# A change to a kernel

A Trainium2 kernel in raw Bass. Each change is traced through the code before it is run; then its result is given, and at the end why.

## The inputs

The reference program's inputs, by name, type and shape:

~~~text
x: float32 [128, 128, 256]
ctx_1024: float32 [128, 128, 256]
L0_xattn_ln1_g: float32 [256]
L0_xattn_ln1_b: float32 [256]
L0_xattn_ln2_g: float32 [256]
L0_xattn_ln2_b: float32 [256]
L0_xattn_ln3_g: float32 [256]
L0_xattn_ln3_b: float32 [256]
L0_xattn_a1_wq: float32 [256, 256]
L0_xattn_a1_wk: float32 [256, 256]
L0_xattn_a1_wv: float32 [256, 256]
L0_xattn_a1_wo: float32 [256, 256]
L0_xattn_a1_bo: float32 [256]
L0_xattn_a2_wq: float32 [256, 256]
L0_xattn_a2_wk: float32 [256, 256]
L0_xattn_a2_wv: float32 [256, 256]
L0_xattn_a2_wo: float32 [256, 256]
L0_xattn_a2_bo: float32 [256]
L0_xattn_ff_w1: float32 [256, 2048]
L0_xattn_ff_b1: float32 [2048]
L0_xattn_ff_w2: float32 [1024, 256]
L0_xattn_ff_b2: float32 [256]
L0_xattn_d_q1: float32 [1]
L0_xattn_d_k1: float32 [1]
L0_xattn_d_v1: float32 [1]
L0_xattn_d_w1: float32 [1]
L0_xattn_d_q2: float32 [1]
L0_xattn_d_k2: float32 [1]
L0_xattn_d_v2: float32 [1]
L0_xattn_d_w2: float32 [1]
~~~

## The kernel

This version passes the check below. Parts that the changes do not touch are left out, as marked.

~~~python
from contextlib import ExitStack
import concourse.bass as bass
from concourse import mybir
F32, F32R, BF16, F16 = mybir.dt.float32, mybir.dt.float32r, mybir.dt.bfloat16, mybir.dt.float16
I8, U8, U16, I32 = mybir.dt.int8, mybir.dt.uint8, mybir.dt.uint16, mybir.dt.int32
ALU = mybir.AluOpType
ACT = mybir.ActivationFunctionType
AX = mybir.AxisListType
P = 128
NB, D, H = 128, 256, 16
DH = D // H
C = D // P
GS = 4
TOK = GS * P
NG = NB // GS
FF = 4 * D
FB = FF // P
# ... lines 18 to 22 left out
JOBS = [
    [("ctxT", 0), ("ctxT", 1), ("down", 1)],
    [("k2", 0), ("wo2", 2)],
    [("k2", 1), ("v2", 0)],
    [("v2", 1), ("wo2", 3)],
    [("ln2T", 0), ("ln2T", 1), ("down", 2)],
    [("q2", 0), ("q2", 1), ("wo1", 0)],
    [("ln3T", 0), ("ln3T", 1), ("down", 3)],
    [("wo1", 1), ("gate", 0), ("gate", 1), ("gate", 2), ("gate", 3)],
    [("up", 0), ("up", 1), ("ln1T", 0), ("ln1T", 1)],
    [("wo1", 2), ("up", 2), ("up", 3)],
    [("q1", 0), ("q1", 1)],
    [("wo1", 3), ("gate", 4), ("gate", 5), ("gate", 6), ("gate", 7)],
    [("up", 4), ("up", 5), ("k1", 0)],
    [("k1", 1), ("up", 6)],
    [("up", 7), ("v1", 0), ("wo2", 0)],
    [("v1", 1), ("wo2", 1), ("down", 0)],
# ... lines 40 to 42 left out
SLOT = {job: n for n, job in enumerate(job for step in JOBS for job in step)}
def group_of(kind, arg):
    if kind in ("ln1T", "q1", "k1", "v1"):
        return 1
    if kind == "wo1":
        return 0
    if kind in ("ctxT", "k2", "v2", "ln2T", "q2"):
        return -1
    if kind == "wo2":
# ... lines 52 to 55 left out
class Iteration:
    def __init__(self, i, like):
        self.i, self.like = i, like
        self.jobs = {}
        for step in JOBS:
            for kind, arg in step:
                if 0 <= like + group_of(kind, arg) < NG:
                    self.jobs[kind, arg] = len(self.jobs)
    def has(self, offset):
        return 0 <= self.like + offset < NG
    def step_jobs(self, t):
        return [j for j in JOBS[t] if j in self.jobs]
    def jobs_before(self):
        first = min(self.like, FIRST_FULL)
        before = sum(len(Iteration(k, k).jobs) for k in range(-1, first))
        if self.like <= FIRST_FULL:
            return before
        full = len(Iteration(FIRST_FULL, FIRST_FULL).jobs)
        if self.like < NG - 1:
            return (self.i - FIRST_FULL) * full + before
        return (NG - 1 - FIRST_FULL) * full + before + sum(len(Iteration(k, k).jobs) for k in range(NG - 1, self.like))
    def job(self, kind, arg):
        return self.jobs_before() + self.jobs[kind, arg]
    def bank(self, kind, arg):
        return SLOT[kind, arg] % NL
    def uses(self, b):
        return sum(self.bank(*j) == b for j in self.jobs)
    def turn_of(self, kind, arg):
        return sum(self.bank(*j) == self.bank(kind, arg) for j in self.jobs if self.jobs[j] < self.jobs[kind, arg])
    def has_duo(self, t):
        return self.has(0) if t < STEPS // 2 else self.has(-1)
    def duo(self, t):
        if self.like == 0:
            return t
        if self.like == NG:
            return STEPS * (NG - 1) + t
        return self.i * STEPS + (t - STEPS // 2)
    def earlier(self):
        return Iteration(self.i - 1, self.like - 1)
    def ahead(self, t):
        return (self, t) if t < STEPS else (Iteration(self.i + 1, self.like + 1), t - STEPS)
    def back(self, t):
        return (self, t) if t >= 0 else (self.earlier(), t + STEPS)
def build(nc, a, out):
    ctx = ExitStack()
    with ctx:
        def sb(name, shape, dt):
            return ctx.enter_context(nc.sbuf_tensor(name, shape, dt))
        def sem(name):
            return ctx.enter_context(nc.semaphore(name))
        def split(name, shape):
            return sb(name + "_hi", shape, F32R), sb(name + "_lo", shape, F32R)
        W = {k: split(k, [P, C, D]) for k in ("q1", "k1", "v1", "q2", "k2", "v2")}
        W["w1"] = split("w1", [P, C, 2 * FF])
        WO = {k: sb(k, [P, C, D], F32) for k in ("wo1", "wo2")}
        W2 = sb("w2", [P, FB, D], F32)
        ln_g = sb("ln_g", [P, 3, C], F32)
        ln_b = sb("ln_b", [P, 3, C], F32)
        delta = sb("delta", [P, 8], F32)
        inv_delta = sb("inv_delta", [P, 8], F32)
        row_scale = sb("row_scale", [P, 6, C], F32)
        out_scale = sb("out_scale", [P, 2], F32)
        score_scale = sb("score_scale", [P, 2], F32)
        bias_row = sb("bias_row", [P, 3, D], F32)
        v1_bias = sb("v1_bias", [P, D], F32)
        qk_bias = sb("qk_bias", [P, 3, C], F32)
        ff_bias = sb("ff_bias", [P, 2 * FB], F32)
# ... lines 123 to 125 left out
        xin = sb("xin", [P, GS, D], F32)
        xr = sb("xr", [P, GS, D], F32)
        xa = sb("xa", [P, GS, D], F32)
        xb2 = sb("xb2", [P, GS, D], F32)
        x2 = sb("x2", [P, GS, D], F32)
        xb3 = sb("xb3", [P, GS, D], F32)
        h2 = sb("h2", [P, GS, D], F32)
        h3 = sb("h3", [P, GS, D], F32)
# ... lines 134 to 142 left out
        v8 = sb("v8", [P, 2, D], I8)
        qb = [sb(f"qb{s}", [P, C, TOK], BF16) for s in (1, 2)]
        km = [sb(f"km{s}", [P, C, 2, TOK], BF16) for s in (1, 2)]
        vp = [sb(f"vp{s}", [P, GS, 2, H // 2, 32], BF16) for s in (1, 2)]
        o = sb("o", [P, 2, C, P], F32)
        gelu = sb("gelu", [P, 4, TOK], F32)
        y = sb("y", [P, FB, TOK], F32)
        ex = sb("ex", [P, 2, 1024], F32)
        negmax = sb("negmax", [P, 2, 8], F32)
        shift = sb("shift", [P, 2, 8], F32)
        total = sb("total", [P, 2, 8], F32)
        inv_total = sb("inv_total", [P, 2, 8], F32)
        pn = sb("pn", [P, 2, 1024], U16)
        pt = sb("pt", [P, 2, 8, P], F16)
# ... lines 157 to 164 stand in the diff
        scores_done = sem("scores_done"); pv_done = sem("pv_done")
        max_done = sem("max_done"); shift_done = sem("shift_done"); exp_done = sem("exp_done")
        total_done = sem("total_done"); inv_done = sem("inv_done"); norm_done = sem("norm_done")
        pt_in = [sem(f"pt_in{r}") for r in range(2)]; o_done = sem("o_done")
        hi_done = {k: sem(f"{k}_hi") for k in ("ctxT", "ln1T", "ln2T", "ln3T")}
        bn_done = [sem(f"bn_done{s}") for s in (1, 2, 3)]
        mv_done = [sem(f"mv_done{s}") for s in (1, 2, 3)]
        eps_done = [sem(f"eps_done{s}") for s in (1, 2, 3)]
        rstd_done = [sem(f"rstd_done{s}") for s in (1, 2, 3)]
        norm_x = [sem(f"norm_x{s}") for s in (1, 2, 3)]
        qk_cast = [sem(f"qk_cast{s}") for s in (1, 2)]
        v_cast = [sem(f"v_cast{s}") for s in (1, 2)]
        xb1_done = sem("xb1_done"); xb2_done = sem("xb2_done")
        xb3_done = sem("xb3_done")
        w2_in = sem("w2_in")
        pool_waited = sem("pool_waited"); dve_waited = sem("dve_waited"); sp_waited = sem("sp_waited")
        x_v = a["x"].rearrange("(g b) s d -> g s b d", b=GS)
        ctx_v = a["ctx_1024"].rearrange("(g b) s d -> g s b d", b=GS)
        out_v = out.rearrange("(g b) s d -> g s b d", b=GS)
        def of_group(view, g):
            if isinstance(g, int):
                return view[g]
            return view[bass.ds(g, 1)].rearrange("o s b d -> (o s) b d")
        def wait(eng, s, value):
            if not isinstance(value, int) or value > 0:
                eng.wait_ge(s, value)
        def run(eng, body):
            for i in range(-1, FIRST_FULL):
                body(Iteration(i, i))
            with eng.Fori(FIRST_FULL, NG - 1) as i:
                body(Iteration(i, LOOP))
            for i in range(NG - 1, NG + 3):
                body(Iteration(i, i))
        def used_before(it, b):
            first = min(it.like, FIRST_FULL)
            before = sum(Iteration(k, k).uses(b) for k in range(-1, first))
            if it.like <= FIRST_FULL:
                return before
            full = Iteration(FIRST_FULL, FIRST_FULL).uses(b)
            if it.like < NG - 1:
                return (it.i - FIRST_FULL) * full + before
            return (NG - 1 - FIRST_FULL) * full + before + sum(Iteration(k, k).uses(b) for k in range(NG - 1, it.like))
        def wait_emptied(eng, it, kind, arg):
            b = it.bank(kind, arg)
            eng.wait_ge(emptied[b], used_before(it, b) + it.turn_of(kind, arg) + 1)
        def wait_bank(eng, it, kind, arg):
            b = it.bank(kind, arg)
            wait(eng, emptied[b], used_before(it, b) + it.turn_of(kind, arg))
        def wait_all_before(eng, it):
            for b in range(NL):
                wait(eng, emptied[b], used_before(it, b))
        def wait_x2(eng, it):
            wait_emptied(eng, it, "wo2", 3)
            if it.bank("wo2", 2) != it.bank("wo2", 3):
                wait_emptied(eng, it, "wo2", 2)
        def unit(it, t):
            if it.like == 0:
                return t // 2
            if it.like == NG:
                return (STEPS * (NG - 1) + t) // 2
            return it.i * (STEPS // 2) + (t - STEPS // 2) // 2
        def wo_unit(it, kind, s):
            if kind == "wo1":
                return it, 2 * s
            return (it, 8 + 2 * s) if s < 2 else (it.earlier(), 8 + 2 * s)
# ... lines 230 to 261 stand in the diff
                sp.sem_inc(sp_waited, 1)
                wait_emptied(sp, it, "down", 2 * s + 1)
                sp.sem_inc(sp_waited, 1)
                sp.dma_start(of_group(out_v, g)[:, 2 * s:2 * s + 2, :], xb3[:, 2 * s:2 * s + 2, :]).then_inc(out_done, 16)
            def turn(it, t):
                n, r = it.duo(t), t % 2
                sp.wait_ge(norm_done, n + 1)
                sp.sem_inc(sp_waited, 1)
                wait(sp, pv_done, n - 1)
                sp.sem_inc(sp_waited, 1)
                sp.dma_start_transpose(pt[:, r, :, :], pn[:, r, :].bitcast(F16)).then_inc(pt_in[r], 16)
            def body(it):
                i = it.i
                for t in range(STEPS):
# ... lines 276 to 282 stand in the diff
                    if t == 3 and it.has(-3):
                        store(it, i - 3, 0)
                    if t == 8 and it.has(-3):
                        store(it, i - 3, 1)
                    if t == 10 and it.has(0):
                        wait(sp, job_done, it.job("ln1T", 1) + 1 if it.has(1) else it.job("ctxT", 1) + 1)
                        sp.sem_inc(sp_waited, 1)
                        sp.dma_start(xin[:, :, :], of_group(ctx_v, i)).then_inc(ctx_in, 16)
                    if t == 13 and it.has(1):
                        if it.has(0):
                            wait_emptied(sp, it, "wo1", 3)
                            sp.sem_inc(sp_waited, 1)
                            wait_emptied(sp, it, "wo1", 2)
                        sp.sem_inc(sp_waited, 1)
                        sp.dma_start(xr[:, :, :], of_group(x_v, i + 1)).then_inc(xr_in, 16)
            run(sp, body)
# ... lines 299 to 331 stand in the diff
                last.then_inc(job_done, 1)
            def three_passes(dst, w, h, blocks, start_free=True):
                n = 0
                for c in range(blocks):
                    for x, y in ((0, 0), (0, 1), (1, 0)):
                        last = pe.matmul(dst, w(x, c), h(y, c), start=n == 0, stop=n == 3 * blocks - 1)
                        n += 1
                return last
            def feature_job(it, kind, arg, w, m, h):
                three_passes(L[it.bank(kind, arg)][:, :], lambda x, c: W[w][x][:, c, m * P:(m + 1) * P],
                             lambda y, c: h[y][:, c, :], C).then_inc(job_done, 1)
            def token_job(it, kind, arg, w, h, blocks):
                for s in range(2):
                    tok = slice((2 * arg + s) * P, (2 * arg + s + 1) * P)
                    last = three_passes(L[it.bank(kind, arg)][:, s * D:(s + 1) * D], lambda x, c: h[x][:, c, tok],
                                        lambda y, c: W[w][y][:, c, :], blocks)
                last.then_inc(job_done, 1)
            def whole_job(it, kind, arg, h, w, blocks):
                dst = L[it.bank(kind, arg)][:, 0:D]
                for c in range(blocks):
                    last = pe.matmul(dst, h(c), w(c), start=c == 0, stop=c == blocks - 1)
                last.then_inc(job_done, 1)
# ... lines 354 to 358 left out
            def job(it, kind, arg):
                i = it.i
                wait_bank(pe, it, kind, arg)
                if kind == "ctxT":
                    pe.wait_ge(ctx_in, (i - 1) * 16 + 16)
                    transposes(it, kind, arg, xin)
                elif kind == "ln1T":
                    pe.wait_ge(norm_x[0], i + 2)
                    transposes(it, kind, arg, xin)
                elif kind == "ln2T":
                    pe.wait_ge(norm_x[1], i)
                    transposes(it, kind, arg, h2)
                elif kind == "ln3T":
                    pe.wait_ge(norm_x[2], i - 1)
                    transposes(it, kind, arg, h3)
                elif kind in ("q1", "k1", "q2", "k2"):
                    wait_transposed(it, kind, arg, {"q1": "ln1T", "k1": "ln1T", "q2": "ln2T", "k2": "ctxT"}[kind])
                    feature_job(it, kind, arg, kind, arg, hq)
                elif kind in ("v1", "v2"):
                    wait_transposed(it, kind, arg, {"v1": "ln1T", "v2": "ctxT"}[kind])
                    token_job(it, kind, arg, kind, hq, C)
                elif kind in ("gate", "up"):
                    wait_transposed(it, kind, arg, "ln3T")
                    feature_job(it, kind, arg, "w1", arg + (FB if kind == "gate" else 0), hf)
                elif kind == "down":
                    if arg == 0:
                        wait_emptied(pe, it, "up", FB - 2)
                        wait_emptied(pe, it, "up", FB - 1)
                    tok = slice(arg * P, (arg + 1) * P)
                    whole_job(it, kind, arg, lambda c: y[:, c, tok], lambda c: W2[:, c, :], FB)
                else:
                    src, step = wo_unit(it, kind, arg)
                    pe.wait_ge(o_done, unit(src, step) + 1)
                    r = (step // 2) % 2
                    whole_job(it, kind, arg, lambda c: o[:, r, c, :], lambda c: WO[kind][:, c, :], C)
            def scores(it, t):
                n, att, s, hf_ = it.duo(t), t // 8, t // 2 % GS, t % 2
                wait(pe, exp_done, (n - 1) * 2)
                pe.wait_ge(qk_cast[att], (it.i - att + 1) * 4)
                for q in range(2):
                    p = 2 * hf_ + q
                    rows = slice(32 * p, 32 * p + 32)
                    for c in range(C):
                        last = pe.matmul(S[:, p, c * 256:(c + 1) * 256].rearrange("p (h k) -> p h k", h=2),
                                         qb[att][rows, c, s * P:(s + 1) * P], km[att][rows, c, :, s * P:(s + 1) * P],
                                         start=True, stop=True)
                last.then_inc(scores_done, 1)
            def pv(it, t):
                n, att, s, hf_, r = it.duo(t), t // 8, t // 2 % GS, t % 2, t % 2
                if hf_ == 0:
                    wait(pe, o_done, unit(it, t))
                    pe.wait_ge(v_cast[att], (it.i - att + 1) * 2)
                pe.wait_ge(pt_in[r], (unit(it, t) + 1) * 16)
                for q in range(2):
                    p = 2 * hf_ + q
                    for c in range(C):
                        for par in range(2):
                            last = pe.matmul(O[32 * p:32 * p + 32, c * P:(c + 1) * P],
                                             vp[att][:, s, par, 4 * c + p, :], pt[:, r, 4 * q + 2 * c + par, :],
# ... lines 418 to 423 stand in the diff
                        scores(f, ft)
                    b, bt = it.back(t - 2)
                    jobs = it.step_jobs(t)
                    head = 0 if t % 2 == 0 and jobs and jobs[0][0][:2] == "wo" else 1
                    for j in jobs[:head]:
                        job(it, *j)
                    tail = 3 if jobs and jobs[0][0].endswith("T") else 2
                    for j in jobs[head:tail]:
                        job(it, *j)
                    f, ft = it.ahead(t + 2)
                    if t % 2 == 0 and f.has_duo(ft):
# ... lines 435 to 447 stand in the diff
                n, r, att = it.duo(t), t % 2, t // 8
                if q == 0:
                    act.wait_ge(shift_done, n + 1)
                    wait(act, norm_done, n - 1)
                for h in range(4 * q, 4 * q + 4):
                    kw = {"accum_out": total[:, r, h:h + 1]} if q >= 2 - ACT_SUMS[t] else {}
                    last = act.activation(ex[:, r, h * P:(h + 1) * P], S[:, 2 * r + q, (h % 4) * P:(h % 4 + 1) * P],
                                          ACT.Exp, bias=shift[:, r, h:h + 1], scale=scale_reg[att], **kw)
                last.then_inc(exp_done, 1)
            def o_out(it, t):
                act.wait_ge(pv_done, it.duo(t) + 1)
                act.activation(o[:, t // 2 % 2, :, :].rearrange("p c n -> p (c n)"), O[:, 0:C * P],
                               ACT.Copy, scale=2.0 ** 24).then_inc(o_done, 1)
            def job(it, kind, arg):
                i, bank = it.i, it.bank(kind, arg)
                if kind in ("ctxT", "ln1T", "ln2T", "ln3T"):
                    act.wait_ge(job_done, it.job(kind, arg) + 1)
                    dst = hf_hi if kind == "ln3T" else hq_hi
                    act.activation(dst[:, arg, :], L[bank][:, :], ACT.Copy).then_inc(hi_done[kind], 1)
                elif kind in ("q1", "k1", "q2", "k2"):
# ... lines 468 to 471 left out
                    wait(act, qk_cast[st], g * 4 + k - 1)
                    col = {"q1": 0, "k1": 1, "q2": 2}.get(kind)
                    bias = 0.0 if col is None else qk_bias[:, col, arg:arg + 1]
                    act.activation(q8[:, st, k % 2, :], L[bank][:, :], ACT.Identity, bias=bias).then_inc(emptied[bank], 1)
                elif kind == "gate":
                    act.wait_ge(job_done, it.job(kind, arg) + 1)
                    act.activation(gelu[:, arg % 4, :], L[bank][:, :], ACT.Gelu,
                                   bias=ff_bias[:, FB + arg:FB + arg + 1]).then_inc(emptied[bank], 1)
            def ln_norm(st, dst, x, g):
                act.wait_ge(rstd_done[st], g + 1)
                for s in range(GS):
                    last = act.activation(dst[:, s, :], x[:, s, :], ACT.Identity, scale=rstd[:, st, s:s + 1],
                                          bias=offset[:, st, s:s + 1])
                last.then_inc(norm_x[st], 1)
            def layer_norms(it, t):
                i = it.i
                if t == 2 and it.has(-1):
                    ln_norm(1, h2, xa, i - 1)
                if t == 5 and it.has(-2):
                    ln_norm(2, h3, x2, i - 2)
                if t == 6 and it.has(1):
                    ln_norm(0, xin, xin, i + 1)
# ... lines 494 to 508 left out
                    layer_norms(it, t)
            run(act, body)
        @block.vector
        def _(dve):
            done = [0]
            def chain(ins):
                ins.then_inc(const_done, 1)
                done[0] += 1
                dve.wait_ge(const_done, done[0])
            chain(dve.memset(half_parity[:, 0:1], 0.0))
            chain(dve.memset(half_parity[:, 1:2], 1.0))
            for p in range(4):
                chain(dve.memset(half_parity[32 * p:32 * p + DH, 0:1], 1.0))
                chain(dve.memset(half_parity[32 * p:32 * p + DH, 1:2], 0.0))
# ... lines 523 to 531 stand in the diff
            for n, d in ((4, 5), (5, 6)):
                chain(dve.tensor_copy(row_scale[:, n, :], inv_delta[:, d:d + 1].to_broadcast([P, C])))
            for s in range(2):
# ... lines 535 to 542 stand in the diff
                    last = dve.tensor_scalar(src[:, c], src[:, c], col, None, ALU.mult)
                if scale:
# ... lines 545 to 579 stand in the diff
                n, r = it.duo(t), t % 2
                dve.wait_ge(scores_done, n + 1)
                wait(dve, exp_done, (n - 1) * 2)
                dve.tensor_reduce(negmax[:, r, :], heads(S[:, 2 * r:2 * r + 2, :].rearrange("p a n -> p (a n)")), AX.X, ALU.max,
                                  negate=True).then_inc(max_done, 1)
            def max_shift(it, t):
                n, r = it.duo(t), t % 2
                dve.wait_ge(max_done, n + 1)
                dve.tensor_scalar(shift[:, r, :], negmax[:, r, :], score_scale[:, t // 8:t // 8 + 1], None,
                                  ALU.mult).then_inc(shift_done, 1)
            def total_count(it, t):
                made = [k for k in range(STEPS) if ACT_SUMS[k] < 2]
                done = len([k for k in made if k <= t])
                half = len([k for k in made if k < STEPS // 2])
                if it.like == 0:
                    return done
                return it.i * len(made) - (len(made) - half) + done - (half if it.like == NG else 0)
            def row_sum(it, t):
# ... lines 598 to 600 left out
                if m:
                    dve.tensor_reduce(total[:, r, 0:m], heads(ex[:, r, 0:m * P]), AX.X, ALU.add).then_inc(total_done, 1)
            def sum_inverse(it, t):
# ... lines 604 to 606 left out
                wait(dve, norm_done, n - 1)
                dve.reciprocal(inv_total[:, r, :], total[:, r, :]).then_inc(inv_done, 1)
            def cast(it, kind, arg):
# ... lines 610 to 613 left out
                src = q8[:, st, k % 2, :]
                if kind[0] == "q":
                    dve.tensor_copy(qb[st][:, arg, :], src).then_inc(qk_cast[st], 1)
                else:
                    dve.tensor_scalar(km[st][:, arg, 0, :], src, half_parity[:, 0:1], None, ALU.mult)
                    dve.tensor_scalar(km[st][:, arg, 1, :], src, half_parity[:, 1:2], None,
                                      ALU.mult).then_inc(qk_cast[st], 1)
            def job(it, kind, arg):
                i, bank = it.i, it.bank(kind, arg)
                g = i + group_of(kind, arg)
                if kind in ("ctxT", "ln1T", "ln2T", "ln3T"):
                    dve.wait_ge(job_done, it.job(kind, arg) + 1)
                    dve.wait_ge(hi_done[kind], g * C + arg + 1)
                    hi, lo = (hf_hi, hf_lo) if kind == "ln3T" else (hq_hi, hq_lo)
                    dve.tensor_tensor(lo[:, arg, :], L[bank][:, :], hi[:, arg, :].bitcast(F32),
                                      ALU.subtract).then_inc(emptied[bank], 1)
                elif kind in ("v1", "v2"):
                    st = int(kind[1]) - 1
                    dve.wait_ge(job_done, it.job(kind, arg) + 1)
                    wait(dve, v_cast[0], v_casts(it, st, arg, 0))
                    wait(dve, v_cast[1], v_casts(it, st, arg, 1))
                    src = L[bank][:, :].rearrange("p (s n) -> p s n", s=2)
                    if st == 0:
                        dve.tensor_tensor(v8[:, :, :], src, v1_bias[:, :].unsqueeze(1).to_broadcast([P, 2, D]),
                                          ALU.add).then_inc(emptied[bank], 1)
                    else:
                        dve.tensor_copy(v8[:, :, :], src).then_inc(emptied[bank], 1)
                    wait_emptied(dve, it, kind, arg)
                    last_products(it, st)
                    for par in range(2):
                        v_in = v8[:, :, :].rearrange("p s (a h d) -> p s a h d", h=2, d=DH)[:, :, :, par, :]
                        v_out = vp[st][:, 2 * arg:2 * arg + 2, par, :, par * DH:(par + 1) * DH]
                        last = dve.tensor_copy(v_out, v_in)
                    last.then_inc(v_cast[st], 1)
                elif kind == "wo1":
                    dve.wait_ge(job_done, it.job(kind, arg) + 1)
                    dve.wait_ge(xb1_done, g + 1)
                    if arg == 0 and it.has(-1):
                        dve.wait_ge(xb2_done, i)
                    dve.tensor_tensor(xa[:, arg, :], L[bank][:, 0:D], xr[:, arg, :], ALU.add).then_inc(emptied[bank], 1)
                elif kind == "wo2":
                    dve.wait_ge(job_done, it.job(kind, arg) + 1)
                    dve.wait_ge(xb2_done, g + 1)
                    if arg == 0 and it.has(-2):
                        dve.wait_ge(xb3_done, i - 1)
                    dve.tensor_tensor(x2[:, arg, :], L[bank][:, 0:D], xb2[:, arg, :], ALU.add).then_inc(emptied[bank], 1)
                elif kind == "up":
                    dve.wait_ge(job_done, it.job(kind, arg) + 1)
                    wait_emptied(dve, it, "gate", arg)
                    dve.scalar_tensor_tensor(out=y[:, arg, :], in0=L[bank][:, :], scalar=ff_bias[:, arg:arg + 1],
                                             in1=gelu[:, arg % 4, :], op0=ALU.add, op1=ALU.mult).then_inc(emptied[bank], 1)
                elif kind == "down":
                    dve.wait_ge(job_done, it.job(kind, arg) + 1)
                    dve.wait_ge(xb3_done, g + 1)
                    dve.tensor_tensor(xb3[:, arg, :], L[bank][:, 0:D], xb3[:, arg, :], ALU.add).then_inc(emptied[bank], 1)
            def v_casts(it, st, arg, other):
                if other == st:
                    return (it.i + (1 if st == 0 else -1)) * 2 + arg
                if st == 0:
                    return it.i * 2 if it.has(-1) else 0
                return (it.i + 1) * 2 if it.has(0) else NG * 2
            def last_scores(it, st):
                if st == 0 and it.has(0):
                    dve.wait_ge(scores_done, it.duo(7) + 1)
                if st == 1 and it.earlier().has(-1):
                    dve.wait_ge(scores_done, it.earlier().duo(15) + 1)
            def last_products(it, st):
                if st == 0 and it.has(0):
                    dve.wait_ge(pv_done, it.duo(7) + 1)
                if st == 1 and it.earlier().has(-1):
                    dve.wait_ge(pv_done, it.earlier().duo(15) + 1)
            def ln_stats(it, st, x, g):
                for s in range(GS):
                    last = dve.bn_stats(bn[:, st, s, :], x[:, s, :])
                last.then_inc(bn_done[st], 1)
                dve.wait_ge(bn_done[st], g + 1)
                dve.sem_inc(dve_waited, 1)
                for s in range(GS):
                    last = dve.bn_aggr(mv[:, st, s, :], bn[:, st, s, :])
                last.then_inc(mv_done[st], 1)
            def late(it, t, kind, arg):
                jobs = it.step_jobs(t)
                n = len(jobs)
                while n > 0 and jobs[n - 1][0] in ("wo1", "wo2", "down") and jobs[n - 1] != ("wo2", 3):
                    n -= 1
                return (kind, arg) in jobs[n:]
            def layer_norms(it, t):
                i = it.i
                if t == 0 and it.has(-1):
                    wait_all_before(dve, it)
                    ln_stats(it, 1, xa, i - 1)
# ... lines 705 to 713 stand in the diff
                    if b1.has_duo(t1):
                        row_sum(b1, t1)
                    for j in b1.step_jobs(t1):
                        if late(b1, t1, *j):
                            job(b1, *j)
                    if b1.has_duo(t1):
                        sum_inverse(b1, t1)
                    f, ft = it.ahead(t + 1)
                    if f.has_duo(ft):
                        row_max(f, ft)
                    jobs = [j for j in it.step_jobs(t) if not late(it, t, *j)]
                    turns = 2 if jobs and jobs[0][0].endswith("T") else 0
                    if t % 2 and jobs and jobs[0][0] == "wo1":
                        turns = 1
                    for j in jobs[:turns]:
                        job(it, *j)
                    if f.has_duo(ft):
                        max_shift(f, ft)
                    for kind, arg in b1.step_jobs(t1):
                        if kind in ("q1", "k1", "q2", "k2"):
                            cast(b1, kind, arg)
# ... lines 735 to 740 stand in the diff
            pool.memset(ident_f[:, :], 0.0).then_inc(const_pool, 1)
# ... lines 742 to 748 stand in the diff
                wait(pool, pt_in[r], unit(it, t) * 16)
                pool.sem_inc(pool_waited, 1)
                low = pn[:, r, :].bitcast(U8).rearrange("p (h k b) -> p h k b", k=P, b=2)
                for h in range(8):
                    last = pool.tensor_scalar(low[:, h, :, 0], ex[:, r, h * P:(h + 1) * P],
                                              inv_total[:, r, h:h + 1], inv_delta[:, 4 * att + 3:4 * att + 4],
                                              ALU.mult, ALU.mult)
                last.then_inc(norm_done, 1)
            def ln_rstd(it, st, g):
                pool.wait_ge(mv_done[st], g + 1)
                wait(pool, norm_x[st], g)
                pool.sem_inc(pool_waited, 1)
                pool.tensor_scalar(neg_mean[:, st, :], mv[:, st, :, 0], -1.0, None, ALU.mult)
                pool.tensor_scalar(var_eps[:, st, :], mv[:, st, :, 1], EPS, None, ALU.add).then_inc(eps_done[st], 1)
# ... lines 763 to 765 left out
                pool.tensor_tensor(offset[:, st, :], neg_mean[:, st, :], rstd[:, st, :], ALU.mult).then_inc(rstd_done[st], 1)
            def with_bias(dst, src, n):
                return pool.tensor_tensor(dst[:, :, :], src[:, :, :], bias_row[:, n, :].unsqueeze(1).to_broadcast([P, GS, D]),
                                          ALU.add)
            def body(it):
                i = it.i
                for t in range(STEPS):
# ... lines 773 to 775 left out
                    if t == 1 and it.has(-1):
                        ln_rstd(it, 1, i - 1)
                    if t == 4 and it.has(-2):
                        ln_rstd(it, 2, i - 2)
                    if t == 4 and it.has(-1):
                        wait_all_before(pool, it)
                        if it.has(-2):
                            wait_x2(pool, it)
                        with_bias(xb2, xa, 1).then_inc(xb2_done, 1)
                    if t == 5 and it.has(1):
                        ln_rstd(it, 0, i + 1)
                    if t == 12 and it.has(-2):
# ... lines 788 to 790 left out
                    if t == 15 and it.has(1):
# ... lines 792 to 794 left out
_INS = ["x", "ctx_1024", "ln1_g", "ln1_b", "ln2_g", "ln2_b", "ln3_g", "ln3_b", "a1_wq", "a1_wk", "a1_wv", "a1_wo", "a1_bo",
        "a2_wq", "a2_wk", "a2_wv", "a2_wo", "a2_bo", "ff_w1", "ff_b1", "ff_w2", "ff_b2",
        "d_q1", "d_k1", "d_v1", "d_w1", "d_q2", "d_k2", "d_v2", "d_w2"]
def kernel(**inputs):
# ... lines 799 to 808 left out
    out = nc.dram_tensor("out", (NB, P, D), F32, kind="ExternalOutput").ap()
    build(nc, aps, out)
    return run_bass_kernel_spmd(nc, [arrays], core_ids=[0]).results[0]["out"]
~~~

## The check

Each version is built for the chip and then run in the instruction-level simulator with its race detector on. The run must end, and the outputs must be finite and agree with the reference within bounds. A version can fail by a data race, a semaphore race, a deadlock, NaN or inf, wrong values, a read of memory that it has not written, or a refusal by the build. The simulator fills memory that was never written with NaN and refuses most reads of bytes that still belong to an earlier tile.

## Change 1, to the kernel above

~~~diff
--- before.py
+++ after.py
@@ -157,8 +157,8 @@
         S = ctx.enter_context(nc.psum_tensor("S", [P, 4, 512], F32))
         O = ctx.enter_context(nc.psum_tensor("O", [P, 512], F32))
         L = [ctx.enter_context(nc.psum_tensor(f"L{b}", [P, 512], F32)) for b in range(NL)]
-        par_in = sem("par_in"); w_in = sem("w_in"); const_done = sem("const_done"); const_pool = sem("const_pool")
-        par_done = sem("par_done"); w_raw_used = sem("w_raw_used"); w_step = sem("w_step")
+        par_in = sem("par_in"); w_in = [sem(f"w_in{n}") for n in range(3)]; const_done = sem("const_done"); const_pool = sem("const_pool")
+        par_done = sem("par_done"); raw_done = sem("raw_done"); raw_read = sem("raw_read"); w_split = sem("w_split")
         x_in = sem("x_in"); ctx_in = sem("ctx_in"); xr_in = sem("xr_in"); out_done = sem("out_done")
         job_done = sem("job_done")
         emptied = [sem(f"emptied{b}") for b in range(NL)]
@@ -230,32 +230,26 @@
         def cast_order(kind, arg):
             return {"q1": 0, "k1": 2, "k2": 0, "q2": 2}[kind] + arg
         block = ctx.enter_context(nc.Block())
-        stage = ex[:, :, :].rearrange("p r n -> p (r n)")
+        stage = [ex[:, :, :].rearrange("p r n -> p (r n)"), gelu[:, :, :].rearrange("p r n -> p (r n)"),
+                 y[:, 0:4, :].rearrange("p r n -> p (r n)"), y[:, 4:8, :].rearrange("p r n -> p (r n)")]
+        bias_wide = h3[:, 0, 0:C * P].rearrange("p (c n) -> p c n", c=C)
+        PROJ = [("q1", "k1", "v1", "wo1"), ("q2", "k2", "v2", "wo2")]
         w_dram = {
             "q1": "a1_wq", "k1": "a1_wk", "v1": "a1_wv", "wo1": "a1_wo",
             "q2": "a2_wq", "k2": "a2_wk", "v2": "a2_wv", "wo2": "a2_wo",
         }
-        PIECES = [["q1", "k1", "v1", "wo1"], ["q2", "k2", "v2", "wo2"], ["w1", 0], ["w1", 1]]
         @block.sync
         def _(sp):
             sp.sem_inc(out_done, 16)
-            with nc.allow_non_contiguous_dma(reason="small parameters, once"):
-                for s in range(3):
-                    sp.dma_start(ln_g[:, s, :], a[f"ln{s + 1}_g"].rearrange("(c p) -> p c", p=P)).then_inc(par_in, 16)
-                    sp.dma_start(ln_b[:, s, :], a[f"ln{s + 1}_b"].rearrange("(c p) -> p c", p=P)).then_inc(par_in, 16)
-                for n, k in enumerate(("q1", "k1", "v1", "w1", "q2", "k2", "v2", "w2")):
-                    sp.dma_start(delta[:, n:n + 1], a[f"d_{k}"].rearrange("(o n) -> o n", o=1).to_broadcast([P, 1])).then_inc(par_in, 16)
-                for n, k in enumerate(("a1_bo", "a2_bo", "ff_b2")):
-                    sp.dma_start(bias_row[:, n, :], a[k].rearrange("(o n) -> o n", o=1).to_broadcast([P, D])).then_inc(par_in, 16)
-                sp.dma_start(ff_bias[:, :], a["ff_b1"].rearrange("(m p) -> p m", p=P)).then_inc(par_in, 16)
-            for n, piece in enumerate(PIECES):
-                wait(sp, w_step, n)
-                if piece[0] == "w1":
-                    sp.dma_start(stage, a["ff_w1"][piece[1] * P:(piece[1] + 1) * P, :]).then_inc(w_in, 64)
-                else:
-                    for j, k in enumerate(piece):
-                        sp.dma_start(stage[:, j * C * D:(j + 1) * C * D].rearrange("p (c n) -> p c n", c=C),
-                                     a[w_dram[k]].rearrange("(c p) n -> p c n", p=P)).then_inc(w_in, 16)
+            def load_proj(n):
+                for j, k in enumerate(PROJ[n]):
+                    sp.dma_start(stage[n][:, j * C * D:(j + 1) * C * D].rearrange("p (c n) -> p c n", c=C),
+                                 a[w_dram[k]].rearrange("(c p) n -> p c n", p=P)).then_inc(w_in[n], 16)
+            load_proj(0)
+            sp.dma_start(xin[:, :, :], of_group(x_v, 0)).then_inc(x_in, 16)
+            for c in range(C):
+                sp.dma_start(stage[2 + c], a["ff_w1"][c * P:(c + 1) * P, :]).then_inc(w_in[2], 16)
+            load_proj(1)
             sp.dma_start(W2[:, :, :], a["ff_w2"].rearrange("(f p) n -> p f n", p=P)).then_inc(w2_in, 16)
             def store(it, g, s):
                 wait_emptied(sp, it.earlier() if s == 0 else it, "down", 2 * s)
@@ -276,7 +270,7 @@
                     b, bt = it.back(t - 2)
                     if b.has_duo(bt):
                         turn(b, bt)
-                    if t == 1 and it.has(1):
+                    if t == 1 and it.has(1) and it.has(0):
                         wait(sp, job_done, it.job("ctxT", 1) + 1 if it.has(-1) else it.jobs_before())
                         sp.sem_inc(sp_waited, 1)
                         sp.dma_start(xin[:, :, :], of_group(x_v, i + 1)).then_inc(x_in, 16)
@@ -299,33 +293,32 @@
             sp.wait_ge(out_done, NG * 2 * 16 + 16)
         @block.tensor
         def _(pe):
-            bias_wide = gelu[:, 0, 0:C * P].rearrange("p (c n) -> p c n", c=C)
+            def raw_bias(dst, src, m, col, blocks):
+                for c in range(blocks):
+                    last = pe.matmul(dst, src[:, c * D + m * P:c * D + (m + 1) * P], col(c), start=c == 0, stop=c == blocks - 1)
+                return last
             pe.wait_ge(par_done, 1)
-            for n, piece in enumerate(PIECES):
-                pe.wait_ge(w_in, 64 * (n + 1))
-                if piece[0] == "q1":
-                    for j in range(2):
-                        for m in range(C):
-                            for c in range(C):
-                                pe.matmul(L[0][:, j * C + m:j * C + m + 1],
-                                          stage[:, (j * C + c) * D + m * P:(j * C + c) * D + (m + 1) * P],
-                                          ln_b[:, 0, c:c + 1], start=c == 0, stop=c == C - 1)
-                    for c in range(C):
-                        last = pe.matmul(L[1][:, 0:D], bias_wide[:, c, :], stage[:, (2 * C + c) * D:(2 * C + c + 1) * D],
-                                         start=c == 0, stop=c == C - 1)
-                elif piece[0] == "q2":
+            pe.wait_ge(w_in[0], 64)
+            for j in range(2):
+                for m in range(C):
+                    raw_bias(L[0][:, j * C + m:j * C + m + 1], stage[0][:, j * C * D:(j + 1) * C * D], m,
+                             lambda c: ln_b[:, 0, c:c + 1], C)
+            for c in range(C):
+                last = pe.matmul(L[1][:, 0:D], bias_wide[:, c, :], stage[0][:, (2 * C + c) * D:(2 * C + c + 1) * D],
+                                 start=c == 0, stop=c == C - 1)
+            last.then_inc(raw_done, 1)
+            pe.wait_ge(const_pool, 2)
+            def raw_products(it, t):
+                wait(pe, emptied[t], used_before(it, t))
+                if t < C:
+                    pe.wait_ge(w_in[2], C * 16)
+                    for m in range(2 * FB):
+                        last = raw_bias(L[t][:, m:m + 1], stage[2 + t], m, lambda c: ln_b[:, 2, t:t + 1], 1)
+                else:
+                    pe.wait_ge(w_in[1], 64)
                     for m in range(C):
-                        for c in range(C):
-                            last = pe.matmul(L[0][:, 2 * C + m:2 * C + m + 1], stage[:, c * D + m * P:c * D + (m + 1) * P],
-                                             ln_b[:, 1, c:c + 1], start=c == 0, stop=c == C - 1)
-                elif piece[0] == "w1":
-                    c = piece[1]
-                    for m in range(2 * FB):
-                        last = pe.matmul(O[:, c * 2 * FB + m:c * 2 * FB + m + 1], stage[:, m * P:(m + 1) * P],
-                                         ln_b[:, 2, c:c + 1], start=True, stop=True)
-                last.then_inc(w_raw_used, 1)
-            pe.wait_ge(w_step, len(PIECES))
-            pe.wait_ge(w2_in, 16)
+                        last = raw_bias(L[t][:, m:m + 1], stage[1], m, lambda c: ln_b[:, 1, c:c + 1], C)
+                last.then_inc(raw_done, 1)
             def transposes(it, kind, c, src):
                 for s in range(GS):
                     last = pe.transpose(L[it.bank(kind, c)][:, s * P:(s + 1) * P], src[:, s, c * P:(c + 1) * P], ident_f[:, :])
@@ -418,6 +411,12 @@
                                              start=par == 0, stop=par == 1, skip_group_check=True)
                 last.then_inc(pv_done, 1)
             def body(it):
+                if it.like == -1:
+                    pe.wait_ge(w_split, 1)
+                if it.like == 1:
+                    pe.wait_ge(w_split, 2)
+                if it.like == 2:
+                    pe.wait_ge(w2_in, 16)
                 for t in range(STEPS):
                     f, ft = it.ahead(t + 1)
                     if t % 2 == 0 and f.has_duo(ft):
@@ -435,13 +434,26 @@
                         scores(f, ft)
                     for j in jobs[tail:]:
                         job(it, *j)
+                    if it.like == 0 and t < 3:
+                        raw_products(it, t)
+                    if it.like == 0 and t == 3:
+                        pe.wait_ge(raw_read, 1)
                     if b.has_duo(bt):
                         pv(b, bt)
             run(pe, body)
         @block.scalar
         def _(act):
             scale_reg = [act.alloc_register(f"score_scale{s}") for s in (1, 2)]
-            act.wait_ge(par_done, 1)
+            with nc.allow_non_contiguous_dma(reason="small parameters, once"):
+                for s in range(3):
+                    act.dma_start(ln_g[:, s, :], a[f"ln{s + 1}_g"].rearrange("(c p) -> p c", p=P)).then_inc(par_in, 16)
+                    act.dma_start(ln_b[:, s, :], a[f"ln{s + 1}_b"].rearrange("(c p) -> p c", p=P)).then_inc(par_in, 16)
+                for n, k in enumerate(("q1", "k1", "v1", "w1", "q2", "k2", "v2", "w2")):
+                    act.dma_start(delta[:, n:n + 1], a[f"d_{k}"].rearrange("(o n) -> o n", o=1).to_broadcast([P, 1])).then_inc(par_in, 16)
+                for n, k in enumerate(("a1_bo", "a2_bo", "ff_b2")):
+                    act.dma_start(bias_row[:, n, :], a[k].rearrange("(o n) -> o n", o=1).to_broadcast([P, D])).then_inc(par_in, 16)
+                act.dma_start(ff_bias[:, :], a["ff_b1"].rearrange("(m p) -> p m", p=P)).then_inc(par_in, 16)
+            act.wait_ge(par_done, 2)
             for s in range(2):
                 act.reg_load(scale_reg[s], score_scale[0:1, s:s + 1].bitcast(I32))
             def exps(it, t, q):
@@ -523,9 +535,11 @@
             chain(dve.memset(minus_half[:, :], -0.5))
             for s in range(2):
                 chain(dve.memset(vp[s][:, :, :, :, :], 0.0))
+            dve.memset(pn[:, :, :], 0).then_inc(const_done, 1)
+            done[0] += 1
             dve.wait_ge(par_in, 16 * 18)
-            bias_wide = gelu[:, 0, 0:C * P].rearrange("p (c n) -> p c n", c=C)
-            chain(dve.tensor_copy(bias_wide, ln_b[:, 0, :].unsqueeze(2).to_broadcast([P, C, P])))
+            dve.wait_ge(const_done, done[0])
+            dve.tensor_copy(bias_wide, ln_b[:, 0, :].unsqueeze(2).to_broadcast([P, C, P])).then_inc(par_done, 1)
             chain(dve.reciprocal(inv_delta[:, :], delta[:, :]))
             for n, (stg, d) in enumerate(((0, 0), (0, 1), (0, 2), (1, 4))):
                 chain(dve.tensor_scalar(row_scale[:, n, :], ln_g[:, stg, :], inv_delta[:, d:d + 1], None, ALU.mult))
@@ -535,8 +549,7 @@
                 chain(dve.tensor_tensor(out_scale[:, s:s + 1], delta[:, 4 * s + 3:4 * s + 4], delta[:, 4 * s + 2:4 * s + 3], ALU.mult))
                 chain(dve.tensor_scalar(score_scale[:, s:s + 1], delta[:, 4 * s:4 * s + 1], delta[:, 4 * s + 1:4 * s + 2], SCALE,
                                         ALU.mult, ALU.mult))
-            dve.wait_ge(const_pool, 2)
-            dve.memset(pn[:, :, :], 0).then_inc(par_done, 1)
+            dve.sem_inc(par_done, 1)
             def split_weight(name, src, sel, scale):
                 hi, lo = W[name]
                 for c, col in scale:
@@ -545,35 +558,40 @@
                     chain(last)
                 chain(dve.tensor_copy(sel(hi), src))
                 return dve.tensor_tensor(sel(lo), src, sel(hi).bitcast(F32), ALU.subtract)
-            used = 0
-            for n, piece in enumerate(PIECES):
-                dve.wait_ge(w_in, 64 * (n + 1))
-                used += 1
-                dve.wait_ge(w_raw_used, used)
-                if n == 0:
-                    chain(dve.tensor_scalar(v1_bias[:, :], L[1][:, 0:D], inv_delta[:, 2:3], None, ALU.mult))
-                    for j in range(2):
-                        chain(dve.tensor_scalar(qk_bias[:, j, :], L[0][:, j * C:(j + 1) * C], inv_delta[:, j:j + 1], None, ALU.mult))
-                if n == 1:
-                    chain(dve.tensor_scalar(qk_bias[:, 2, :], L[0][:, 2 * C:3 * C], inv_delta[:, 4:5], None, ALU.mult))
-                if n == 3:
+            def split_proj(n, j):
+                k = PROJ[n][j]
+                src = stage[n][:, j * C * D:(j + 1) * C * D].rearrange("p (c n) -> p c n", c=C)
+                if k[0] == "w":
+                    return dve.tensor_scalar(WO[k][:, :, :], src, out_scale[:, n:n + 1], None, ALU.mult)
+                rs = ("q1", "k1", "v1", "q2", "k2", "v2").index(k)
+                return split_weight(k, src, lambda x: x[:, :, :], [(c, row_scale[:, rs, c:c + 1]) for c in range(C)])
+            def split_first():
+                dve.wait_ge(raw_done, 1)
+                chain(dve.tensor_scalar(v1_bias[:, :], L[1][:, 0:D], inv_delta[:, 2:3], None, ALU.mult))
+                for j in range(2):
+                    chain(dve.tensor_scalar(qk_bias[:, j, :], L[0][:, j * C:(j + 1) * C], inv_delta[:, j:j + 1], None, ALU.mult))
+                for j in range(4):
+                    last = split_proj(0, j)
+                last.then_inc(w_split, 1)
+            def split_rest(t):
+                if t == 3:
+                    dve.wait_ge(raw_done, 1 + 3)
                     for c in range(C):
-                        chain(dve.tensor_tensor(ff_bias[:, :], O[:, c * 2 * FB:(c + 1) * 2 * FB], ff_bias[:, :], ALU.add))
-                if piece[0] == "w1":
-                    c = piece[1]
-                    last = split_weight("w1", stage.rearrange("p (c n) -> p c n", c=1), lambda x: x[:, c:c + 1, :],
-                                 [(0, ln_g[:, 2, c:c + 1])])
-                else:
-                    for j, k in enumerate(piece):
-                        src = stage[:, j * C * D:(j + 1) * C * D].rearrange("p (c n) -> p c n", c=C)
-                        if k[0] == "w":
-                            last = dve.tensor_scalar(WO[k][:, :, :], src, out_scale[:, n:n + 1], None, ALU.mult)
-                        else:
-                            rs = ("q1", "k1", "v1", "q2", "k2", "v2").index(k)
-                            cols = [(c, row_scale[:, rs, c:c + 1]) for c in range(C)]
-                            last = split_weight(k, src, lambda x: x[:, :, :], cols)
-                last.then_inc(w_step, 1)
-                dve.wait_ge(w_step, n + 1)
+                        chain(dve.tensor_tensor(ff_bias[:, :], L[c][:, 0:2 * FB], ff_bias[:, :], ALU.add))
+                    dve.tensor_scalar(qk_bias[:, 2, :], L[2][:, 0:C], inv_delta[:, 4:5], None, ALU.mult).then_inc(raw_read, 1)
+                if 3 <= t < 9:
+                    c, n = (t - 3) // 3, (t - 3) % 3
+                    hi, lo = W["w1"]
+                    if n == 0:
+                        chain(dve.tensor_scalar(stage[2 + c], stage[2 + c], ln_g[:, 2, c:c + 1], None, ALU.mult))
+                    elif n == 1:
+                        chain(dve.tensor_copy(hi[:, c, :], stage[2 + c]))
+                    else:
+                        dve.tensor_tensor(lo[:, c, :], stage[2 + c], hi[:, c, :].bitcast(F32), ALU.subtract)
+                if 9 <= t < 13:
+                    last = split_proj(1, t - 9)
+                    if t == 12:
+                        last.then_inc(w_split, 1)
             def heads(ap):
                 return ap.rearrange("p (h k) -> p h k", k=P)
             def row_max(it, t):
@@ -705,9 +723,11 @@
                 if t == 3 and it.has(-2):
                     wait_x2(dve, it)
                     ln_stats(it, 2, x2, i - 2)
-                if t == 4 and it.has(1):
+                if t == 4 and it.has(1) and it.has(0):
                     dve.wait_ge(x_in, (i + 2) * 16)
                     ln_stats(it, 0, xin, i + 1)
+                if it.like == 0:
+                    split_rest(t)
             def body(it):
                 for t in range(STEPS):
                     b1, t1 = it.back(t - 1)
@@ -735,6 +755,9 @@
                     for j in jobs[turns:]:
                         job(it, *j)
                     layer_norms(it, t)
+            dve.wait_ge(x_in, 16)
+            ln_stats(Iteration(-1, -1), 0, xin, 0)
+            split_first()
             run(dve, body)
         @block.gpsimd
         def _(pool):
@@ -742,7 +765,7 @@
             pool.wait_ge(const_pool, 1)
             pool.affine_select(out=ident_f[:, :], in_=ident_f[:, :], compare_op=ALU.not_equal, fill=1.0, base=0,
                                pattern=[[-1, P]], channel_multiplier=1).then_inc(const_pool, 1)
-            pool.wait_ge(par_done, 1)
+            pool.wait_ge(par_done, 2)
             def normalise(it, t):
                 n, r, att = it.duo(t), t % 2, t // 8
                 pool.wait_ge(inv_done, n + 1)
~~~

### Trace

1. The diff, in order.
   - Semaphores: `w_in` becomes three; `raw_done`, `raw_read` and `w_split` replace `w_raw_used` and `w_step`.
   - `stage` becomes four views: `ex`, `gelu`, `y[:, 0:4]`, `y[:, 4:8]`. `bias_wide` moves to `h3`.
   - SP issues all weight loads and the first `xin` load with no waits between them.
   - SP, body: the `xin` load at t == 1 now also needs `it.has(0)`.
   - PE: the first bias products stay in the prologue. The rest move to `raw_products` at like 0, t = 0..2, into L[0], L[1], L[2].
   - PE: waits on `w_split`, `w2_in` and `raw_read` are placed in the body.
   - ACT issues the parameter DMAs. ACT and Pool wait for `par_done` 2.
   - DVE: `par_done` is incremented twice. Splitting becomes `split_first` and `split_rest(t)`.
   - DVE: the first `ln_stats` moves ahead of `run`.

2. Shapes. `ex` is 2*1024 = 2048 columns, `gelu` 4*512 = 2048, and each half of `y` 4*512 = 2048. A projection set needs 4*C*D = 2048, and one row block of `ff_w1` needs 2*FF = 2048. `raw_bias` with m = 15 and c = 0 reads columns 1920:2048, inside the view. `h3[:, 0, 0:256]` holds `bias_wide` exactly. No tensor is added. The products keep f32 SBUF operands and PSUM outputs, which suits TensorE.

3. Parameters. The ACT DMAs number 6 + 8 + 3 + 1 = 18, and DVE waits `par_in` for 16*18, the full total. The `memset` of `pn` increments `const_done`, `done[0]` rises with it, and DVE waits for it before going on. Can PE's `wait_ge(par_done, 1)` be met by the wrong increment? The first comes from the `tensor_copy` into `bias_wide`. The second is a `sem_inc`, a sequencer operation, but every `chain` before it waited for a later DVE instruction on a strict FIFO engine. The order is fixed. ACT and Pool wait for 2, which covers `score_scale`, `inv_delta`, `bias_row` and `pn`.

4. The identity. DVE's old wait for `const_pool` 2 covered PE indirectly. PE now has `pe.wait_ge(const_pool, 2)` itself, before any transpose. DVE does not read `ident_f` in the printed lines.

5. Weight DMAs. `w_in[0]` receives four times 16, waited as 64. `w_in[2]` receives two times 16, waited as C * 16 = 32. `w_in[1]` is waited as 64. Each wait takes the full total of its semaphore, so the Trainium skill's warning (DMA Bandwidth & Descriptors) about partial counts from DMAs sharing a semaphore is respected. DVE no longer waits on `w_in`, but `raw_done` comes from PE instructions issued after those waits, so the landed data is ordered through PE.

6. First set. PE writes L[0] and L[1] and increments `raw_done` to 1. DVE waits for 1, reads both banks, then splits `ex`. PE's first body has `wait_ge(w_split, 1)`, so no PE write meets these reads. The increment to 1 sits on the last `WO["wo1"]` write, behind q1, k1 and v1 on the same FIFO engine. ACT writes `ex` only after `shift_done`, which DVE gives later. `v1_bias` and the first two columns of `qk_bias` are also written before `w_split`, and ACT's q1 job follows through `job_done`.

7. Does `raw_products` overwrite a live L bank? With like = 0 only groups 0 and 1 exist. Steps 0 to 4 hold ctxT, k2, v2, wo2, ln2T and down entries, none present; the first present job is ("wo1", 0) at step 5. Waiting `emptied[t]` for `used_before` therefore covers every earlier job, all from iteration -1. Those are emptied by ACT or by DVE after ACT's `hi_done`. `L` has as many banks as PSUM leaves: S takes 4 and O takes 1 of 8, so indices 0..2 fit if NL is 3; its definition is left out.

8. Accumulation. For t < 2 each column is one product with start and stop. For t = 2 each column finishes both c before the next start. As the skill's PSUM page states, a start clears written-bits over the bank and not data, so finished columns survive. `raw_done` reaches 2, 3, 4. DVE at t = 3 waits for 4, adds L[0] and L[1] into `ff_bias` with chained steps, then reads L[2] and increments `raw_read`. PE waits for that at t = 3, before wo1 at step 5. The values match the removed O-bank sums.

9. Can the `raw_read` wait close a cycle? DVE at step 3 first needs `row_max` of duo 4. PE issues scores 3 and 4 at t = 2, ahead of the wait. Scores 4 need `exp_done` 6, that is duos 0..2. Exp of duo 2 needs `norm_done` 1. `sum_inverse` of duo 2 also needs `norm_done` 1. Pool's duo 0 needs `inv_done` 1 and no `pt_in`. None needs pv of duo 1, the item behind PE's wait. ACT's order is partly left out, but scores 4 already had to precede pv 1 in PE order, so exp 2 cannot stand behind `o_out` of unit 0. No cycle appears.

10. The `emptied` waits at t = 0..2 need jobs of iteration -1, at the latest DVE's v1 job at step 15, which the wait at t = 0 needs. That step needs scores of duo 0, issued by PE at step 14. This closes too.

11. `split_rest` by hand: t = 3, 4, 5 scale, copy and subtract for c = 0; t = 6, 7, 8 do c = 1; t = 9..12 split q2, k2, v2 and wo2. In-place scaling and the copy are chained before the next reader. `w_split` becomes 2 at t = 12. PE waits for 2 at like 1, where q2, k2, v2 and wo2 first occur; w1 is first read at like 2. DVE at steps up to 12 of like 0 needs nothing from PE at like 1, since duos 8..15 are absent there.

12. Borrowed buffers. ACT first writes `gelu` and `h3`, and DVE first writes `y` as a result, at like 2, behind `job_done` or PE progress past `w_split` 2. `down` reads W2 from like 2 on, where the `w2_in` wait stands. It is emitted if like 2 is unrolled; `FIRST_FULL` is left out, but groups down to -3 make the first full iteration 3.

13. `xin`. The early load raises `x_in` to 16 and DVE waits 16 before statistics of group 0. The skipped t == 1 load and t == 4 statistics belong only to like -1. The like 0 load waits for all iteration -1 jobs and gives 32, matching `(i + 2) * 16`. `bn_done[0]` and `mv_done[0]` keep counts 1, 2, and so on.

14. Weighing: every moved read has a writer and a wait. The riskiest access is `raw_products` writing L[0..2] inside the pipeline. It is closed in front by `wait(pe, emptied[t], used_before(it, t))` and behind by `pe.wait_ge(raw_read, 1)`. The remaining doubt lies in ACT's unprinted order and the omitted constants. The forecast is that the version passes.

Verdict before the run: it passes the check (chance of passing: 84 in 100).

### Result

The version passed the check. It also gave the right result on a Trainium2 chip.

## Why change 1 passed

A near version failed with a data race:

~~~text
PsumBankConflict: PSUM bank conflict (core 0): PE WRITE(L0) and the earlier DVE READ(L0) both use PSUM bank 5, partitions 0-31, and nothing orders them: the earlier instruction is DVE instruction #64 and engine PE is only synchronized with DVE instructions through #63.
Prior Instruction I-5557 : DVE TensorTensor wait:S[v_cast1]>=1 out=[dt.int8@v8_set:[[512, 128], [1, 512]]] in=[dt.float32@L0_set:[[512, 128], [1, 512]], dt.float32@v1_bias_set:[[256, 128], [0, 2], [1, 256]]] op=AluOpType.add  update:S[emptied0]++1
[cut]
~~~

From that version to this one:

~~~diff
--- before.py
+++ after.py
@@ -309,5 +309,6 @@
             last.then_inc(raw_done, 1)
             pe.wait_ge(const_pool, 2)
-            def raw_products(t):
+            def raw_products(it, t):
+                wait(pe, emptied[t], used_before(it, t))
                 if t < C:
                     pe.wait_ge(w_in[2], C * 16)
@@ -435,5 +436,5 @@
                         job(it, *j)
                     if it.like == 0 and t < 3:
-                        raw_products(t)
+                        raw_products(it, t)
                     if it.like == 0 and t == 3:
                         pe.wait_ge(raw_read, 1)
~~~

The easiest place to break was `raw_products(it, 0)`: at like 0, PE writes bias products into L[0] in the running pipeline, just after iteration -1 used the same bank. With three L banks, the slots put q1 0, k1 0 and v1 1 of iteration -1 in L[0], so `used_before` gives 3. `wait(pe, emptied[t], used_before(it, t))` therefore holds PE until the third emptying, which is DVE's v1 1 read.

The near version lacks exactly that line. Its message names a PE write of L0 against a DVE TensorTensor that reads L0 and `v1_bias`, writes `v8` and increments `emptied0`. The wait `v_cast1>=1` matches arg 1 of v1 in iteration -1. PE was synchronised with DVE only through #63, and the read was #64.

The rule is in the message and on the PSUM skill page: two engines' accesses to one bank and the same partitions need an order. The page adds that the hardware does not arbitrate. The page's 8 banks, less four for S and one for O, leave three for L, and the message's bank 5 for L0 agrees.

After the products, `raw_done` 4 orders DVE's reads, and `raw_read` keeps later PE jobs off the banks.

The trace in hindsight. The forecast was right. Steps 7 and 14 decided it: they name the `emptied` wait as the guard before the writes and `raw_read` as the guard behind.

Step 7 is false where it says the earlier jobs "are emptied by ACT or by DVE after ACT's `hi_done`". The v1 job waits for `job_done` and the `v_cast` semaphores, not `hi_done`, and DVE itself increments `emptied`; it is the job in the message.

Recounts of steps 8, 9 and 13 hold: `raw_done` 4, `exp_done` 6, `x_in` 32. Step 7's NL, step 9's ACT order and step 12's `FIRST_FULL` rested on left-out lines. The pass settles the doubt about a cycle on the checked run, and the chip result was also right.

To carry over. When set-up products move into a running pipeline and borrow its PSUM banks, count each bank's earlier uses and check that the writing engine waits for the last reader. Then check that the borrowed bank is read before its next regular job.
